# A change to a kernel

A Trainium2 kernel in Tile. Each change is traced through the code before it is run; then its result is given, and at the end why.

## The kernel

This version passes the check below. Parts that the changes do not touch are left out, as marked.

~~~python
from contextlib import ExitStack
import concourse.bass as bass
import concourse.tile as tile
from concourse import mybir
from concourse.masks import make_identity
from concourse._compat import with_exitstack
F32 = mybir.dt.float32
U32 = mybir.dt.uint32
BF16 = mybir.dt.bfloat16
AF = mybir.ActivationFunctionType
ALU = mybir.AluOpType
AX = mybir.AxisListType
PSUM = bass.MemoryType.PSUM
DRAM = bass.MemoryType.DRAM
P = 128
TOPK = 4
PER = P - 2
BIG = float(2**23)
@with_exitstack
def kernel_body(
    ctx: ExitStack,
    tc: tile.TileContext,
# ... lines 23 to 35 left out
):
    nc = tc.nc
    N, D = x.shape
    assert D == P
    T = -(-N // P)
    TAIL = N - (T - 1) * P
    KBS = [(k0, min(512, N - k0)) for k0 in range(0, N, 512)]
    NKB = len(KBS)
    GROUPS = [(t, min(t + 4, T)) for t in range(0, T, 4)]
    L0_RES = 5
    TAIL_RES = 6
    def width(t):
        return TAIL if t == T - 1 else P
    def cols(t):
        return slice(t * P, t * P + width(t))
    consts = ctx.enter_context(tc.tile_pool(name="consts", bufs=1))
    keep = ctx.enter_context(tc.tile_pool(name="keep", bufs=1))
    small = ctx.enter_context(tc.tile_pool(name="small", bufs=2))
    lay = ctx.enter_context(tc.tile_pool(name="lay", bufs=1))
    big = ctx.enter_context(tc.tile_pool(name="big", bufs=4))
    dram = ctx.enter_context(tc.tile_pool(name="dram", bufs=1, space=DRAM))
    ps_s = ctx.enter_context(tc.tile_pool(name="ps_s", bufs=2, space=PSUM))
    ps_a = ctx.enter_context(tc.tile_pool(name="ps_a", bufs=1, space=PSUM))
    def pin(ins):
        return tc.keep_in_program_order(ins)
    resident = {}
    pools = {}
    def chunk(i):
        if i in resident:
            return resident[i]
        if i >= T - pools["n"]:
            c = resident[i] = pools["res"].tile([P, N + 1], F32, name=f"res{i}")
        else:
            c = big.tile([P, N + 1], F32, name="chunk", tag="big")
        pin(nc.sync.dma_start(c[: width(i), :N], adjT[i * P : i * P + width(i), :]))
        if i == T - 1:
            pools["apart"] = True
        return c
    def last_rows():
        pools["apart"] = False
        for g in range(1, 4):
            pin(
                nc.sync.dma_start(
                    resident[T - 1][32 * g : 32 * g + TAIL, :N], adjT[(T - 1) * P :, :]
                )
            )
    def spread(y, queue):
        for g in range(1, 4):
            queue.dma_start(y[32 * g : 32 * g + TAIL, T - 1, :], y[:TAIL, T - 1, :])
    rows_open = ExitStack()
    res_rows = rows_open.enter_context(tc.tile_pool(name="rows", bufs=1))
    pools.update(res=res_rows, n=L0_RES)
    xs = keep.tile([P, T, D], F32, name="xs")
    nc.vector.memset(xs[:, T - 1, :], 0.0)
    pin(nc.sync.dma_start(xs[:, : T - 1, :], x[: (T - 1) * P, :].rearrange("(t p) f -> p t f", p=P)))
    FIRST = 4
    for i in range(FIRST):
        resident[i] = chunk(i)
        if i == 0:
            pin(nc.sync.dma_start(xs[:TAIL, T - 1, :], x[(T - 1) * P :, :]))
    ident = consts.tile([P, P], F32, name="ident")
    make_identity(nc, ident)
    ones = consts.tile([P, P], F32, name="ones")
    nc.vector.memset(ones, 1.0)
    ln_eps = consts.tile([P, 1], F32, name="ln_eps")
    nc.vector.memset(ln_eps, 1e-5)
    d2_eps = consts.tile([P, 1], F32, name="d2_eps")
    nc.vector.memset(d2_eps, 1e-10)
    def load_w(name, w):
        t = consts.tile([P, P], F32, name=name)
        nc.gpsimd.dma_start(t, w)
        return t
    def load_b(name, b):
        t = consts.tile([P, P], F32, name=name)
        nc.gpsimd.dma_start(t, bass.AP(tensor=b.tensor, offset=b.offset, ap=[[0, P], [1, P]]))
        return t
# ... lines 112 to 116 left out
    a_nat = consts.tile([P, 2], F32, name="a_nat")
# ... lines 118 to 121 left out
    ident_b = consts.tile([P, P], BF16, name="ident_b")
    nc.vector.tensor_copy(ident_b, ident)
    ones_b = consts.tile([P, P], BF16, name="ones_b")
    nc.vector.memset(ones_b, 1.0)
    node_id = consts.tile([P, T], F32, name="node_id")
    nc.gpsimd.iota(node_id, [[P, T]], base=0, channel_multiplier=1, allow_small_or_imprecise_dtypes=True)
    behind = consts.tile([P, T], F32, name="behind")
    nc.gpsimd.iota(behind[:, : T - 1], [[-P, T - 1]], base=N - P, channel_multiplier=0, allow_small_or_imprecise_dtypes=True)
    nc.vector.memset(behind[:, T - 1 :], 0.0)
    starts = consts.tile([P, T - 1], F32, name="starts")
    nc.gpsimd.iota(starts, [[PER, T - 1]], base=PER, channel_multiplier=0, allow_small_or_imprecise_dtypes=True)
    forty = consts.tile([P, 1], F32, name="forty")
    nc.vector.memset(forty, 40.0)
    zero = consts.tile([P, 2 * T], F32, name="zero")
    nc.vector.memset(zero, 0.0)
    tri = consts.tile([P, P], BF16, name="tri")
# ... lines 138 to 142 left out
    from_2 = consts.tile([P, P], F32, name="from_2")
    nc.gpsimd.iota(from_2, [[1, P]], base=-2, channel_multiplier=0, allow_small_or_imprecise_dtypes=True)
    tiles = consts.tile([P, T], F32, name="tiles")
    nc.gpsimd.iota(tiles, [[1, T]], base=0, channel_multiplier=0, allow_small_or_imprecise_dtypes=True)
    no_id = consts.tile([P, T], F32, name="no_id")
    no_r = consts.tile([P, T], F32, name="no_r")
    for v, base, fill in ((no_id, N - 1, 1e6), (no_r, N + 1, -1e5)):
        nc.gpsimd.affine_select(
            out=v, in_=zero[:, :T], pattern=[[-PER, T]], compare_op=ALU.is_ge, fill=fill, base=base, channel_multiplier=-1
        )
    nc.vector.memset(no_r[:2, :], -1e5)
    LAST = -(-(N - (T - 1) * PER + 3) // 16) * 16
    HALF = KBS[NKB // 2][0]
    table = dram.tile([P * (T - 1) + LAST, N + 1], F32, name="table")
    turn = [0]
    def evacuate(dst, src):
        turn[0] ^= 1
        if turn[0]:
            nc.vector.tensor_copy(dst, src)
        else:
            nc.scalar.copy(dst, src)
    def acc(b):
        return ps_a.tile([P, 512], F32, name=f"acc{b}")
    def warm(p, n):
        for _ in range(n):
            pin(
                nc.tensor.matmul(
                    p, ident_b, ident_b[:, None, :].to_broadcast([P, 4, P]), start=True, stop=True
                )
            )
    def span(g):
        return slice(GROUPS[g][0] * P, min(GROUPS[g][1] * P, N))
    def layernorm_relu(dst, g):
        t0, t1 = GROUPS[g]
        n = t1 - t0
        st = small.tile([P, 4, 6], F32, name="ln_st")
        mv = small.tile([P, 4, 2], F32, name="ln_mv")
        rs = small.tile([P, 4], F32, name="ln_rs")
        for t in range(t0, t1):
            nc.vector.bn_stats(st[:, t - t0, :], xs[:, t, :])
            nc.vector.bn_aggr(mv[:, t - t0, :], st[:, t - t0, :])
        root = nc.scalar.activation(rs[:, :n], mv[:, :n, 1], AF.Sqrt, bias=ln_eps)
        nc.vector.reciprocal(rs[:, :n], rs[:, :n])
        nm = small.tile([P, 4], F32, name="ln_nm")
        nc.vector.scalar_tensor_tensor(
            nm[:, :n], mv[:, :n, 0], -1.0, rs[:, :n], op0=ALU.mult, op1=ALU.mult
        )
        for t in range(t0, t1):
            o = t - t0
            nc.scalar.activation(
                dst[:, t, :],
                xs[:, t, :],
                AF.Relu,
                scale=rs[:, o : o + 1],
                bias=nm[:, o : o + 1],
            )
        return root
    def scale_nodes(dst, src, v, t0, t1):
        nc.vector.tensor_tensor(
            dst[:, t0:t1, :],
            src[:, t0:t1, :],
            v[:, t0:t1, None].to_broadcast([P, t1 - t0, D]),
            ALU.mult,
        )
    def inv_sqrt(name, v):
        r = small.tile([P, T], F32, name=name + "_s")
        nc.scalar.activation(r, v, AF.Sqrt)
        d = keep.tile([P, T], F32, name=name)
        nc.vector.reciprocal(d, r)
        return d
    def transposed(dst, src, g, copy=evacuate):
        t0, t1 = GROUPS[g]
        p = ps_s.tile([P, 512], F32, name="ps")
        for t in range(t0, t1):
            o = (t - t0) * P
            nc.tensor.transpose(
                p[:, o : o + width(t)], src[: width(t), t, :], ident[: width(t), : width(t)]
            )
        copy(dst[:, span(g)], p[:, : span(g).stop - span(g).start])
    def node_product(srcT, w, g, use, behind=False):
        t0, t1 = GROUPS[g]
        p = ps_s.tile([P, 4, P], F32, name="ps")
        for t in range(t0, t1):
            if w is None:
                nc.tensor.transpose(p[: width(t), t - t0, :], srcT[:, cols(t)], ident)
            else:
                mm = nc.tensor.matmul(
                    p[: width(t), t - t0, :], srcT[:, cols(t)], w, start=True, stop=True
                )
                if behind and t == t0:
                    pin(mm)
        for t in range(t0, t1):
            use(t, p[: width(t), t - t0, :])
    def aggregate(y, done, more=None, kept=0, back=1, first=1):
        out = [acc(b) for b in range(NKB)]
        last = T - pools["n"]
        def product(i, b):
            k0, n = KBS[b]
            r = slice(32 * (b % 4), 32 * (b % 4) + TAIL) if i == T - 1 else slice(0, P)
            nc.tensor.matmul(
                out[b][:, :n],
                y[r, i, :],
                chunk(i)[r, k0 : k0 + n],
                start=(i == 0),
                stop=(i == T - 2),
            )
        for i in range(last):
            if more is not None:
                more(i)
            resident[i] = chunk(i)
            if i > 2 and T - 1 in resident and pools["apart"]:
                last_rows()
            for b in range(NKB):
                product(i, b)
            if i < last - kept:
                del resident[i]
            if i >= back and (i - back) % 2 == 0:
                absent = [j for j in range(last, T) if j not in resident]
                for j in absent[: first if i == back else 1]:
                    chunk(j)
        if more is not None:
            for i in range(last, T):
                more(i)
        for b in range(NKB):
            product(T - 1, b)
        for b in range(NKB):
            for i in range(last, T - 1):
                product(i, b)
            if b:
                done(b - 1, out)
        done(NKB - 1, out)
    NG = len(GROUPS)
    degs = keep.tile([P, T], F32, name="degs")
    nc.vector.memset(degs, 1.0)
    l0 = ExitStack()
    res = l0.enter_context(tc.tile_pool(name="l0_res", bufs=1))
    sums = [ps_s.tile([P, 512], F32, name="ps") for _ in range(2)]
    h0 = lay.tile([P, T, D], F32, name="h0", tag="Z")
    h0T = lay.tile([P, N], F32, name="h0T", tag="T")
    y1 = lay.tile([P, T, D], F32, name="y1", tag="Y")
    hw2 = lay.tile([P, T, D], F32, name="hw2", tag="H")
    nc.vector.memset(y1[:, T - 1, :], 0.0)
    nc.vector.memset(hw2[:, T - 1, :], 0.0)
    def weighted(g, part):
        t0, t1 = GROUPS[g]
        if part == 0:
            p = acc(g % 2)
            for t in range(t0, t1):
                o = (t - t0) * P
                mm = nc.tensor.transpose(
                    p[:, o : o + width(t)], h0[: width(t), t, :], ident[: width(t), : width(t)]
                )
                if t == t0:
                    pin(mm)
            nc.scalar.copy(h0T[:, span(g)], p[:, : span(g).stop - span(g).start])
            return
        dst, w = ((y1, w1), (hw2, w2))[part - 1]
        p = acc(2 * part + g % 2)
        for t in range(t0, t1):
            o = (t - t0) * P
            mm = nc.tensor.matmul(
                p[: width(t), o : o + P], h0T[:, cols(t)], w, start=True, stop=True
            )
            if t == t0:
                pin(mm)
        for a, e, n in ((t0, min(t1, T - 1), P), (max(t0, T - 1), t1, TAIL)):
            if a < e:
                (nc.scalar.copy, nc.vector.tensor_copy)[part - 1](
                    dst[:n, a:e, :],
                    p[:n, (a - t0) * P : (e - t0) * P].rearrange("p (t f) -> p t f", f=P),
                )
    for g in range(NG):
        layernorm_relu(h0, g)
    for n_, i in enumerate([*range(T - 2), T - 1, T - 2]):
        c = chunk(i)
        w = width(i)
        if 3 <= n_ < 3 + 3 * NG:
            weighted((n_ - 3) // 3, (n_ - 3) % 3)
        for b, (k0, n) in enumerate(KBS):
            g = 32 * (b % 4)
            nc.tensor.matmul(
                sums[b // 4][g : g + 32, :n],
                ones[:w, :32],
# ... lines 326 to 329 left out
        if i < FIRST:
            del resident[i]
        if n_ >= T - 6:
            warm(acc(0), 3)
    sum_rows = lay.tile([P, 1024], F32, name="sum_rows", tag="U")
    for half, p0, p1 in ((0, 0, 128), (1, 0, 32 * (NKB - 5)), (1, 32 * (NKB - 5), 32 * (NKB - 4))):
        n = KBS[4 * half + p0 // 32][1]
        evacuate(sum_rows[p0:p1, 512 * half : 512 * half + n], sums[half][p0:p1, :n])
    for g0, g1 in [(0, 4)] + [(b, b + 1) for b in range(4, NKB)]:
        pd = acc(max(g0 - 3, 0))
        r0, r1 = 32 * (g0 % 4), 32 * (g0 % 4 + g1 - g0)
# ... lines 341 to 357 left out
    for t0, t1 in GROUPS:
        scale_nodes(y1, y1, dinv, t0, t1)
    spread(y1, nc.gpsimd)
    uT = lay.tile([P, N], F32, name="u1T", tag="U")
    z = lay.tile([P, T, D], F32, name="z", tag="Z")
    zT = lay.tile([P, N], F32, name="zT", tag="T")
    sq = keep.tile([P, T, 1], F32, name="sq")
    parts = [res.tile([P, 4, 4, 32], BF16, name=f"parts{i}") for i in range(2)]
    for v in parts:
        nc.vector.memset(v, 0.0)
    rest = res.tile([P, T, 2], F32, name="rest")
    sq_rows = res.tile([P, N], BF16, name="sq_rows")
    nc.vector.memset(z[:, T - 1, :], 0.0)
    def make_z(t, p):
        w = width(t)
        nc.vector.scalar_tensor_tensor(
            z[:w, t, :], p, dinv[:w, t : t + 1], b1[:w, :], op0=ALU.mult, op1=ALU.add
        )
    def to_z(g, s1):
        t0, t1 = GROUPS[g]
        k0, n = KBS[g]
# ... lines 379 to 382 left out
        for t in range(t0, t1):
            junk = small.tile([P, D], F32, name="junk")
# ... lines 385 to 390 left out
        def four(v):
            return v.to_broadcast([P, n, 4])
# ... lines 393 to 399 left out
        p = ps_s.tile([P, 512], F32, name="ps")
# ... lines 401 to 412 left out
    wgT = consts.tile([P, P], F32, name="wgT")
    wga = consts.tile([P, 2], F32, name="wga")
    rep = consts.tile([P, P], F32, name="rep")
    wrow = consts.tile([P, P], F32, name="wrow")
    p = ps_s.tile([P, 512], F32, name="ps")
    pin(nc.tensor.transpose(p[:, :P], wg, ident))
    nc.vector.tensor_copy(wgT, p[:, :P])
    p = ps_s.tile([P, 512], F32, name="ps")
    nc.tensor.matmul(p[:, :2], wgT, a_nat, start=True, stop=True)
    nc.vector.tensor_copy(wga, p[:, :2])
    nc.vector.tensor_scalar(rep, ones, wga[:, 1:2], None, op0=ALU.mult)
    nc.tensor.matmul(
        p[:, P : 2 * P], wga[:, 1:2].to_broadcast([P, P]), ident, start=True, stop=True
    )
    nc.vector.tensor_copy(wrow, p[:, P : 2 * P])
    top_v = res.tile([P, T, 8], F32, name="top_v")
    top_i = res.tile([P, T, 8], U32, name="top_i")
    LATE = T - 5
    strips = []
    nc.vector.memset(top_v[:, T - 1, :], 0.0)
    def strip(t):
        if t == LATE:
            i = T - L0_RES
            del resident[i]
            return res_rows.tile([P, N + 1], F32, name=f"strip{t}", tag=f"res{i}")[:, :N]
        if LATE < t < LATE + 3:
            return lay.tile([P, N], F32, name=f"strip{t}", tag="UZ"[t - LATE - 1])
        return big.tile([P, N + 1], F32, name="strip", tag="big")[:, :N]
    for t in range(T):
        w = width(t)
        s = strip(t)
        zz = [acc(b) for b in range(NKB)]
        for bs in (range(4), range(4, NKB)):
            for b in bs:
                k0, n = KBS[b]
                mm = nc.tensor.matmul(
                    zz[b][:w, :n], zT[:, cols(t)], zT[:, k0 : k0 + n], start=True, stop=False
                )
                if t == 1 and b == 0:
                    pin(mm)
            for b in bs:
                k0, n = KBS[b]
                g = 32 * (b % 4)
                nc.tensor.matmul(
                    zz[b][:w, :n],
                    ones_b[g : g + 3, :w],
                    sq_rows[g : g + 3, k0 : k0 + n],
                    start=False,
                    stop=True,
                )
                copied = nc.scalar.copy(s[:w, k0 : k0 + n], zz[b][:w, :n])
        strips.append(s)
        nc.vector.max(top_v[:w, t, :], s[:w, :])
        if t < LATE:
            nc.vector.max_index(top_i[:w, t, :], top_v[:w, t, :], s[:w, :])
# ... lines 468 to 470 left out
    near_u = res.tile([P, T, TOPK], U32, name="near_u")
    near_t = small.tile([P, T, TOPK], U32, name="near_t")
    def row_numbers(w, t0, t1):
        i, q, u = (v[:w, t0:t1, :TOPK] for v in (top_i, near_t, near_u))
        nc.vector.tensor_scalar(q, i, 7, None, op0=ALU.logical_shift_right)
        nc.vector.tensor_scalar(u, i, 127, None, op0=ALU.bitwise_and)
        nc.vector.scalar_tensor_tensor(u, u, float(T), q, op0=ALU.mult, op1=ALU.add)
    def find_last(t):
        w = width(t)
        pin(nc.vector.max_index(top_i[:w, t, :], top_v[:w, t, :], strips[t][:w, :]))
    sim = res.tile([P, T, TOPK], F32, name="sim")
    pin(
        nc.vector.scalar_tensor_tensor(
            sim, top_v[:, :, :TOPK], -2.0, sq.to_broadcast([P, T, TOPK]), op0=ALU.mult, op1=ALU.add
        )
    )
    pin(nc.vector.tensor_scalar(sim, sim, 0.0, None, op0=ALU.max))
    nc.scalar.activation(sim, sim, AF.Ln, bias=d2_eps)
    nc.scalar.activation(sim, sim, AF.Exp, scale=0.5)
    nc.scalar.activation(sim, sim, AF.Exp, scale=-0.5)
    row_numbers(P, 0, LATE)
    deg2 = small.tile([P, T, 1], F32, name="deg2")
    pin(nc.vector.tensor_reduce(deg2, sim, AX.X, ALU.add))
    deg2s = small.tile([P, T], F32, name="deg2s")
    pin(nc.vector.tensor_tensor(deg2s, deg2[:, :, 0], degs, ALU.add))
    dinv2 = keep.tile([P, T], F32, name="dinv2")
    nc.scalar.activation(deg2s, deg2s, AF.Ln)
    nc.scalar.activation(dinv2, deg2s, AF.Exp, scale=-0.5)
    warm(acc(5), 16)
    y2 = lay.tile([P, T, D], F32, name="y2", tag="Y")
    ydr = dram.tile([P * T, D], F32, name="ydr")
    for i in range(2):
        resident[i] = chunk(i)
    for t0, t1 in ((0, 9), (9, 17), (17, T)):
        for t in range(t0, t1):
            if t % 5 in (1, 3):
                scaled = nc.scalar.mul(y2[:, t, :], hw2[:, t, :], dinv2[:, t : t + 1])
            else:
                nc.vector.tensor_scalar(
                    y2[:, t, :], hw2[:, t, :], dinv2[:, t : t + 1], None, op0=ALU.mult
                )
        pin(
            nc.sync.dma_start(
                ydr.rearrange("(p t) f -> p t f", t=T)[:, t0:t1, :], y2[:, t0:t1, :]
            )
        )
# ... lines 517 to 520 left out
    row_numbers(P, LATE, T - 1)
    row_numbers(TAIL, T - 1, T)
    simd = res.tile([P, T, TOPK], F32, name="simd")
    nc.vector.tensor_tensor(
        simd, sim, dinv2[:, :, None].to_broadcast([P, T, TOPK]), ALU.mult
    )
    near_p = res.tile([P, 1], U32, name="near_p")
    simd_p = res.tile([P, 1], F32, name="simd_p")
    nc.vector.memset(near_p, 0)
    nc.vector.memset(simd_p, 0.0)
    for k in range(TOPK):
        for dst, src in ((near_p, near_u), (simd_p, simd)):
            nc.scalar.dma_start(dst[32 * k : 32 * k + TAIL, :], src[:TAIL, T - 1, k : k + 1])
    four_w = res.tile([P, 32], F32, name="four_w")
    nc.vector.tensor_tensor(four_w, ident[:, 0:32], ident[:, 32:64], ALU.add)
    nc.vector.tensor_tensor(four_w, four_w, ident[:, 64:96], ALU.add)
    nc.vector.tensor_tensor(four_w, four_w, ident[:, 96:128], ALU.add)
    def gathered(idx):
        g = res.tile([P, D], F32, name="gath", bufs=23)
        nc.gpsimd.indirect_dma_start(
            out=g[: idx.shape[0], :],
            out_offset=None,
            in_=ydr[:, :],
            in_offset=bass.IndirectOffsetOnAxis(ap=idx, axis=0),
        )
        return g
    def add_near(t, late=False):
        if t == T - 1:
            g = gathered(near_p)
            nc.vector.tensor_scalar(four_w, four_w, simd_p, None, op0=ALU.mult)
            p = ps_s.tile([P, 512], F32, name="ps")
            nc.tensor.matmul(p[:TAIL, :P], four_w[:, :TAIL], g, start=True, stop=True)
            nc.vector.tensor_tensor(xs[:TAIL, t, :], xs[:TAIL, t, :], p[:TAIL, :P], ALU.add)
            return
        for k in range(TOPK):
            g = gathered(near_u[:, t, k : k + 1])
            term = nc.vector.scalar_tensor_tensor(
                xs[:, t, :],
                g,
                simd[:, t, k : k + 1],
                xs[:, t, :],
                op0=ALU.mult,
                op1=ALU.add,
            )
            if late and k == 0:
                pin(term)
    def vec(name, n=T, dt=F32):
        return keep.tile([P, n], dt, name=name)
    u2T = lay.tile([P, N], F32, name="u2T", tag="U")
    h1 = lay.tile([P, T, D], F32, name="h1", tag="H")
    hT = lay.tile([P, N], F32, name="h1T", tag="T")
    row_all = lay.tile([P, N], F32, name="row_all", tag="Z")
    r_nat, c_nat = vec("r_nat"), vec("c_nat")
    nc.vector.memset(r_nat[:, T - 1 :], -1e30)
    nc.vector.memset(c_nat[:, T - 1 :], -1e30)
    def add_l0(t, p):
        w = width(t)
        nc.vector.scalar_tensor_tensor(
            xs[:w, t, :], p, dinv2[:w, t : t + 1], xs[:w, t, :], op0=ALU.mult, op1=ALU.add
        )
    def to_x1(g, s2):
        k0, n = KBS[g]
        nc.scalar.copy(u2T[:, k0 : k0 + n], s2[g][:, :n])
        node_product(u2T, None, g, add_l0)
    own = keep.tile([P, T, P], BF16, name="own")
    r_ps = []
    def terms(g):
        t0, t1 = GROUPS[g]
        k0, n = KBS[g]
        if not r_ps:
            r_ps.append(acc(0))
        transposed(hT, h1, g, nc.scalar.copy)
        p = ps_s.tile([P, 512], F32, name="ps")
        nc.tensor.matmul(p[:, :n], rep, hT[:, k0 : k0 + n], start=True, stop=True)
        nc.scalar.copy(row_all[:, k0 : k0 + n], p[:, :n])
        for t in range(t0, t1):
            nc.tensor.transpose(
                r_ps[0][: width(t), t : t + 1], row_all[:1, cols(t)], ident[:1, :1]
            )
        nc.vector.tensor_copy(r_nat[:, t0:t1], r_ps[0][:, t0:t1])
    def last_terms(g):
        t0, t1 = GROUPS[g]
        k0, n = KBS[g]
        prod = res.tile([P, 4, D], F32, name="prod")
        nc.vector.tensor_tensor(
            prod[:, : t1 - t0, :],
            h1[:, t0:t1, :],
            wrow[:, None, :].to_broadcast([P, t1 - t0, D]),
            ALU.mult,
        )
        e = min(t1, T - 1)
        nc.vector.tensor_reduce(r_nat[:, t0:e], prod[:, : e - t0, :], AX.X, ALU.add)
        if e < t1:
            nc.vector.tensor_reduce(
                r_nat[:TAIL, e:t1], prod[:TAIL, e - t0 : t1 - t0, :], AX.X, ALU.add
            )
        p = ps_s.tile([P, 512], F32, name="ps")
        for t in range(t0, t1):
            w = width(t)
            o = (t - t0) * P
            nc.tensor.transpose(
                p[:, o : o + w], r_nat[:w, t : t + 1].to_broadcast([w, P]), ident[:w, :w]
            )
        return nc.scalar.copy(row_all[:, k0 : k0 + n], p[:, :n])
    c_ps = []
    def column_terms(g):
        if not c_ps:
            c_ps.append(acc(1))
        for t in range(*GROUPS[g]):
            pin(
                nc.tensor.matmul(
                    c_ps[0][: width(t), t : t + 1], hT[:, cols(t)], wga[:, 0:1], start=True, stop=True
                )
            )
    def own_tiles(g, pool, eng=nc.vector):
        t0, t1 = GROUPS[g]
        for c0, c1, w in ((t0, min(t1, T - 1), P), (max(t0, T - 1), t1, TAIL)):
            n = c1 - c0
            if n <= 0:
                continue
            rows_ = row_all[:w, c0 * P : c0 * P + n * w].rearrange("p (t f) -> p t f", f=w)
            mine = r_nat[:w, c0:c1, None].to_broadcast([w, n, w])
            eq = pool.tile([P, 4, P], BF16, name="eq", tag="spare")[:w, :n, :w]
            pin(nc.vector.tensor_tensor(eq, rows_, mine, ALU.is_equal))
            eng.tensor_tensor(
                eq, eq, tri[:w, None, :w].to_broadcast([w, n, w]), ALU.mult
            )
            o = own[:w, c0:c1, :w]
            nc.vector.tensor_tensor(o, rows_, mine, ALU.is_le)
            eng.tensor_tensor(o, o, eq, ALU.subtract)
    late = {0: (15,), 1: (16,), 2: (17,), 3: (18, 19), 4: ()}
    def done_l0(g, s2):
        to_x1(g, s2)
        if g < NG - 1:
            layernorm_relu(h1, g)
            for t in late[g]:
                add_near(t, late=True)
        if 1 <= g < NG - 1:
            terms(g - 1)
        if g == NG - 1:
            last_terms(g - 1)
        if g > 2:
            column_terms(g - 3)
        if g in (2, 3):
            own_tiles(g - 2, res)
    for t in range(15):
        add_near(t)
    aggregate(y2, done_l0, lambda i: spread(y2, nc.sync) if i == 4 else None, kept=4, back=7)
    transposed(hT, h1, NG - 2, nc.scalar.copy)
    column_terms(NG - 3)
    for t in reversed(range(GROUPS[-1][0], T)):
        add_near(t, late=True)
    layernorm_relu(h1, NG - 1)
    last_row = last_terms(NG - 1)
    transposed(hT, h1, NG - 1, nc.scalar.copy)
    column_terms(NG - 2)
    with tc.issue_after(last_row.ins):
        tables = nc.scalar.preload_act_table_set("natural_log_exp_and_others")
    l0.close()
    l1 = ExitStack()
    flags = l1.enter_context(tc.tile_pool(name="l1_flags", bufs=3))
    spare = l1.enter_context(tc.tile_pool(name="l1_spare", bufs=1))
    row_turn = [0]
    def rowtile(name):
        i = row_turn[0]
        row_turn[0] = (i + 1) % L0_RES
        return res_rows.tile([P, N + 1], F32, name=name, tag=f"res{T - L0_RES + i}")
    cnt, cn, rs_ps = (acc(2), acc(3)), acc(4), acc(5)
    def node_max(name, v, p):
        hi = small.tile([P, 1], F32, name="hi_n")
        nc.vector.tensor_reduce(hi, v, AX.X, ALU.max)
        nc.tensor.matmul(p, hi.to_broadcast([P, P]), ident, start=True, stop=True)
        top = vec(name, 1)
        nc.vector.tensor_reduce(top, p, AX.X, ALU.max)
        return top
    rmax = node_max("rmax", r_nat, r_ps[0][:, 256:384])
    r_n = vec("r_n")
    nc.vector.tensor_scalar(r_n, r_nat, rmax, None, op0=ALU.subtract)
    w_n = vec("w_n")
    with tc.issue_after(tables.ins):
        nc.scalar.activation(w_n, r_n, AF.Exp, scale=0.01)
    id_ps = acc(0)
    later = vec("later")
    nc.vector.memset(later[:, T - 1 :], 0.0)
    rank = vec("rank")
    nc.vector.memset(rank[:, T - 1 :], 0.0)
    seen = lay.tile([P, N], BF16, name="seen", tag="H")
    tot = [ps_s.tile([P, 512], F32, name="ps") for _ in range(2)]
    QUARTER = N // 4
    SPLIT = QUARTER // 2
    assert N % 4 == 0
    def tiles_before(q, n):
        m = q.shape[1]
        ge = spare.tile([P, m, n, T - 1], F32, name=f"ge{n}", tag="spare")
        nc.vector.tensor_tensor(
            ge,
            q[:, :, :, None].to_broadcast([P, m, n, T - 1]),
            starts[:, None, None, :].to_broadcast([P, m, n, T - 1]),
            ALU.is_ge,
        )
        qt = small.tile([P, m, n], F32, name="qt", bufs=1)
        nc.vector.tensor_reduce(qt, ge, AX.X, ALU.add)
        return qt
    def place(t):
        w = width(t)
        rt = r_nat[:w, t : t + 1]
        a, e = t * P, t * P + w
        def count(mask, c0, c1, first):
            b = c0 // 512
            g = 32 * (b % 4)
            nc.tensor.matmul(
                cnt[b // 4][g : g + 32, c0 - 512 * b : c1 - 512 * b],
                ones_b[:w, :32],
                mask,
                start=(t == 0 and first),
                stop=(c1 == e and c1 in (512 * b + 512, N)),
            )
        count(own[:w, t, :w], a, e, True)
        if e < N:
            mk = flags.tile([P, N], BF16, name="mask")
            if t in (2, 6):
                nc.vector.tensor_scalar(
                    mk[:w, e:],
                    row_all[:w, e:],
                    rt,
                    0.0,
                    op0=ALU.is_le,
                    op1=ALU.add,
                    accum_out=later[:w, t : t + 1],
                )
            else:
                nc.vector.tensor_scalar(mk[:w, e:], row_all[:w, e:], rt, None, op0=ALU.is_le)
                nc.scalar.activation(
                    seen[:w, e:], mk[:w, e:], AF.Copy, accum_out=later[:w, t : t + 1]
                )
            for b, (k0, n) in enumerate(KBS):
                c0, c1 = max(e, k0), k0 + n
                if c0 < c1:
                    count(mk[:w, c0:c1], c0, c1, k0 > a)
    def places_of(b):
        t0, t1 = GROUPS[b]
        n = KBS[b][1]
        g = 32 * (b % 4)
        mine = spare.tile([P, 512], F32, name="mine", bufs=2)
        nc.vector.tensor_copy(mine[g : g + 1, :n], cnt[b // 4][g : g + 1, :n])
        for t in range(t0, t1):
            w = width(t)
            o = (t - t0) * P
            nc.tensor.matmul(
                cn[:w, t : t + 1],
                mine[g : g + 1, o : o + w],
                ones[g : g + 1, :1],
                start=True,
                stop=True,
            )
        nc.vector.tensor_tensor(
            later[:, t0:t1], behind[:, t0:t1], later[:, t0:t1], ALU.subtract
        )
        for c0, c1, w in ((t0, min(t1, T - 1), P), (max(t0, T - 1), t1, TAIL)):
            if c0 < c1:
                nc.vector.tensor_tensor(
                    rank[:w, c0:c1], cn[:w, c0:c1], later[:w, c0:c1], ALU.add
                )
        m = t1 - t0
        eng = nc.vector if b == NG - 1 else nc.gpsimd
        qt = tiles_before(rank[:, t0:t1, None], 1)
        at = small.tile([P, 4], F32, name="at")
# ... lines 788 to 790 left out
        hot = spare.tile([P, 4, P], F32, name="hot", tag="mine", bufs=2)
# ... lines 792 to 797 left out
        put = spare.tile([P, 4, 3, T], F32, name="put")
# ... lines 799 to 803 left out
        )
        for c, v in enumerate((node_id, r_n)):
            eng.tensor_tensor(
                put[:, :m, c, :],
# ... lines 808 to 811 left out
        for t in range(t0, t1):
            w = width(t)
            for o, c0, c in ((id_ps, 2, 0), (rs_ps, 0, 1)):
                nc.tensor.matmul(
                    o[: P - c0, :T],
                    hot[:w, t - t0, c0:],
                    put[:w, t - t0, c, :],
                    start=(t == 0),
                    stop=(t == T - 1),
                )
    here = sorted(resident)
    todo = here + [t for t in range(T) if t not in resident]
    assert len(here) == 4 + L0_RES
    def total_chunk(t, n):
        if t in resident:
            return resident.pop(t)
        if n < 2 or n > 10:
            tag = "YU"[n % 2]
            c = lay.tile([P, N], F32, name="chunk" + tag, tag=tag)
        elif n < 6:
            c = big.tile([P, N + 1], F32, name="chunk", tag="big")
        else:
            c = rowtile("chunk")
        w = width(t)
        pin(nc.sync.dma_start(c[:w, :N], adjT[t * P : t * P + w, :]))
        return c
    def total(x_):
        t = todo[x_]
        w = width(t)
        c = early.pop(t, None) or total_chunk(t, x_ - len(here))
        for half in range(2):
            for g in range(4):
                k0 = QUARTER * g + SPLIT * half
                n = (SPLIT, QUARTER - SPLIT)[half]
                nc.tensor.matmul(
                    tot[half][32 * g : 32 * g + 32, :n],
                    w_n[:w, t : t + 1].to_broadcast([w, 32]),
# ... lines 849 to 853 left out
    def node_terms():
        column_terms(NG - 1)
        nc.vector.tensor_copy(c_nat[:, : T - 1], c_ps[0][:, : T - 1])
        nc.vector.tensor_copy(c_nat[:TAIL, T - 1 :], c_ps[0][:TAIL, T - 1 : T])
        cmax = node_max("cmax", c_nat, c_ps[0][:, 384:512])
        nc.vector.tensor_scalar(cmx, cmax, rmax, -1.0, op0=ALU.add, op1=ALU.mult)
        c_n = vec("c_n")
        nc.vector.tensor_scalar(c_n, c_nat, rmax, None, op0=ALU.add)
        nc.vector.tensor_scalar(hb, c_n, 0.0, -0.495, op0=ALU.max, op1=ALU.mult)
        nc.scalar.activation(s_n, c_n, AF.Exp, scale=0.99)
        nc.scalar.activation(sig, hb, AF.Exp)
    cmx = vec("cmx", 1)
    s_n, sig, hb = vec("s_n"), vec("sig"), vec("hb")
    done = 0
    for t in range(T):
        place(t)
        if t % 4 == 3 or t == T - 1:
            places_of(t // 4)
        if t in (2, 5, 8, 11):
            own_tiles(2 + t // 3, spare, nc.gpsimd)
        if t == 16:
            node_terms()
        if 1 <= t <= len(here) + 4 or t in (15, 16, 18, 20):
            total(done)
            done += 1
    moving = []
    def row_place():
        m = big.tile([P, N + 1], F32, name="mov", tag="big")
        moving.append(m)
        return m
    first = row_place()
    nc.gpsimd.memset(first[0:1, :N], 0.0)
    nc.gpsimd.memset(first[:, N : N + 1], 0.0)
    nc.gpsimd.memset(first[0:1, N : N + 1], 1.0)
    for x_ in range(done, T):
        total(x_)
    assert not resident
    sg = lay.tile([P, N], BF16, name="sg", tag="H")
    signs = vec("signs")
    nc.vector.memset(signs[:, T - 1 :], 0.0)
    def signs_of(t):
        w = width(t)
        pin(
            nc.scalar.activation(
                sg[:w, :],
                row_all[:w, :],
                AF.Sign,
                bias=c_nat[:w, t : t + 1],
                accum_out=signs[:w, t : t + 1],
            )
        )
    for t in range(4):
        signs_of(t)
    src_u, rs = vec("src_u", dt=U32), vec("rs")
    nc.vector.tensor_tensor(src_u[:PER, :], id_ps[:PER, :T], no_id[:PER, :], ALU.add)
    def fetch(t):
        m = moving[t] if t < len(moving) else row_place()
        if t:
            pin(nc.vector.memset(m[:, N : N + 1], 0.0))
        nc.gpsimd.indirect_dma_start(
            out=m[2:, :N],
            out_offset=None,
            in_=adjT[:, :],
            in_offset=bass.IndirectOffsetOnAxis(ap=src_u[:PER, t : t + 1], axis=0),
            bounds_check=N - 1,
            oob_is_err=False,
        )
    for t in range(3):
        fetch(t)
    nc.vector.tensor_tensor(rs, rs_ps[:, :T], no_r, ALU.add)
    tots = spare.tile([P, QUARTER], F32, name="tots", tag="spare")
    for half in range(2):
# ... lines 926 to 928 left out
    for g in range(4):
        nc.sync.dma_start(
            first[1:2, QUARTER * g : QUARTER * (g + 1)], tots[32 * g : 32 * g + 1, :]
        )
    wk = vec("wk")
    nc.vector.scalar_tensor_tensor(wk, degs, 0.0, w_n, op0=ALU.not_equal, op1=ALU.mult)
    pw, nw, kn = vec("pw"), vec("nw"), vec("kn")
    nc.scalar.activation(pw, rs, AF.Exp)
    nc.scalar.activation(nw, rs, AF.Exp, scale=0.01)
    nc.vector.tensor_scalar(kn, rs, cmx, None, op0=ALU.max)
    nc.scalar.activation(kn, kn, AF.Exp, scale=-0.99)
    nc.vector.tensor_scalar(pw, pw, pick[:, 0:1], None, op0=ALU.add)
    nc.vector.tensor_scalar(nw, nw, -1.0, pick[:, 1:2], op0=ALU.mult, op1=ALU.add)
    wt = lay.tile([P, T, P], F32, name="wt", tag="U")
    nc.vector.tensor_copy(wt[:, :, 0], pw)
    nc.vector.tensor_copy(wt[:, :, 1], nw)
    def weights(g):
        t0, t1 = GROUPS[g]
        p = ps_s.tile([P, 512], F32, name="ps")
        for t in range(t0, t1):
            o = (t - t0) * P
            mm = nc.tensor.matmul(
                p[:, o : o + P],
                kn[:, t : t + 1].to_broadcast([P, P]),
                ident,
                start=True,
                stop=True,
            )
            if t == t0:
                pin(mm)
        for t in range(t0, t1):
            o = (t - t0) * P
# ... lines 961 to 968 left out
    xw = lay.tile([P, T, D], F32, name="xw", tag="Y")
    def keep_xw(t, p):
        nc.vector.tensor_copy(xw[: width(t), t, :], p)
    q = keep.tile([P, T, 2], F32, name="q")
    hi_u, lo_u = vec("hi_u", dt=U32), vec("lo_u", dt=U32)
    def row_places():
        nc.vector.tensor_scalar(q[:, :, 0], signs, 0.5, N / 2 - 0.25, op0=ALU.mult, op1=ALU.add)
        nc.vector.tensor_scalar(q[:, :, 0], q[:, :, 0], BIG, None, op0=ALU.add)
        nc.vector.tensor_scalar(q[:, :, 0], q[:, :, 0], -BIG, None, op0=ALU.add)
        nc.vector.tensor_scalar(q[:, :, 1], q[:, :, 0], -1.0, None, op0=ALU.add)
        qt = tiles_before(q, 2)
        nc.vector.scalar_tensor_tensor(q, qt, 2.0, q, op0=ALU.mult, op1=ALU.add)
        nc.vector.tensor_scalar(hi_u, q[:, :, 0], 2.0, None, op0=ALU.add)
        nc.vector.tensor_scalar(lo_u, q[:, :, 1], 2.0, None, op0=ALU.add)
    EKBS = KBS[:-1] + [(KBS[-1][0], KBS[-1][1] + 1)]
# ... lines 984 to 988 left out
        for b, (k0, n) in enumerate(EKBS):
# ... lines 990 to 1009 left out
    pin(nc.vector.tensor_scalar(row_all, row_all, rmax, 0.99, op0=ALU.subtract, op1=ALU.mult))
    pin(nc.scalar.activation(row_all, row_all, AF.Exp, bias=forty))
# ... lines 1012 to 1018 left out
    fin = l1.enter_context(tc.tile_pool(name="l1_fin", bufs=1))
    py = [acc(b) for b in range(NKB)]
    rows, factors = {}, {}
    def fetch_rows(t):
        w = width(t)
        lo = big.tile([P, N + 1], F32, name="lo", tag="big")
        hi = fin.tile([P, N + 1], F32, name="hi", bufs=6)
        for dst, idx in ((lo, lo_u), (hi, hi_u)):
            nc.gpsimd.indirect_dma_start(
                out=dst[:w, :],
                out_offset=None,
                in_=table[:, :],
                in_offset=bass.IndirectOffsetOnAxis(ap=idx[:w, t : t + 1], axis=0),
            )
        rows[t] = lo, hi
    def interpolation(ts):
        n = len(ts)
        v = small.tile([P, 2, 5], F32, name="lam", bufs=3)
# ... lines 1037 to 1057 left out
    def parts_of(t):
        return [slice(0, HALF), slice(HALF, N)] if t in (0, T - 2) else [slice(0, N)]
# ... lines 1060 to 1086 left out
        for b, (k0, n) in enumerate(KBS):
# ... lines 1088 to 1096 left out
    before = []
# ... lines 1098 to 1109 left out
    pools.update(res=tl.enter_context(tc.tile_pool(name="t_res", bufs=1)), n=TAIL_RES)
    yT = lay.tile([P, N], F32, name="yT", tag="U")
    attended = lay.tile([P, T, D], F32, name="attended", tag="Y")
    for b, (k0, n) in enumerate(KBS):
        evacuate(yT[:, k0 : k0 + n], py[b][:, :n])
    def attend(t, p):
        w = width(t)
        nc.vector.tensor_scalar(attended[:w, t, :], p, wk[:w, t : t + 1], None, op0=ALU.mult)
        if t == T - 1:
            spread(attended, nc.gpsimd)
    def ahead(step, lead):
        def more(i):
            if i == 0:
                for g in range(min(lead + 1, NG)):
                    step(g)
            elif i % 4 == 0 and i // 4 + lead < NG:
                step(i // 4 + lead)
        return more
    rdeg = keep.tile([P, T], F32, name="rdeg")
    nc.vector.tensor_scalar(rdeg, degs, 1.0, None, op0=ALU.max)
    nc.vector.reciprocal(rdeg, rdeg)
    u3T = lay.tile([P, N], F32, name="u3T", tag="U")
    h2 = lay.tile([P, T, D], F32, name="h2", tag="H")
    h2T = lay.tile([P, N], F32, name="h2T", tag="T")
    def add_x(t, p):
        w = width(t)
        nc.vector.tensor_tensor(xs[:w, t, :], p, xs[:w, t, :], ALU.add)
    def to_h2(g, s3):
        k0, n = KBS[g]
        evacuate(u3T[:, k0 : k0 + n], s3[g][:, :n])
        node_product(u3T, None, g, add_x)
        layernorm_relu(h2, g)
        if g == NG - 1:
            spread(h2, nc.gpsimd)
    aggregate(
        attended, to_h2, ahead(lambda g: node_product(yT, None, g, attend), 1), back=3, first=3
    )
    def own(i):
        if i % 2 == 0 and 4 <= i < 4 + 2 * NG:
            g = (i - 4) // 2
            transposed(h2T, h2, g)
            node_product(h2T, ws, g, add_x)
    u4T = lay.tile([P, N], F32, name="u4T", tag="U")
    h3 = lay.tile([P, T, D], F32, name="h3", tag="Y")
    def add_l2(t, p):
        w = width(t)
        nc.vector.scalar_tensor_tensor(
            xs[:w, t, :], p, rdeg[:w, t : t + 1], xs[:w, t, :], op0=ALU.mult, op1=ALU.add
        )
    def to_h3(g, s4):
        k0, n = KBS[g]
        evacuate(u4T[:, k0 : k0 + n], s4[g][:, :n])
        node_product(u4T, wn, g, add_l2)
        layernorm_relu(h3, g)
        if g == NG - 1:
            spread(h3, nc.gpsimd)
    aggregate(h2, to_h3, own)
    u5T = lay.tile([P, N], F32, name="u5T", tag="Z")
    def add_l3(t, p):
        w = width(t)
        r = small.tile([P, D], F32, name="l3")
# ... lines 1171 to 1182 left out
    def to_out(g, s5):
        k0, n = KBS[g]
        evacuate(u5T[:, k0 : k0 + n], s5[g][:, :n])
        node_product(u5T, w3, g, add_l3)
    aggregate(h3, to_out)
_INS = [
# ... lines 1189 to 1201 left out
def kernel(**inputs):
# ... lines 1203 to 1209 left out
    for name in _INS:
# ... lines 1211 to 1213 left out
        args.append(
            nc.dram_tensor(
# ... lines 1216 to 1218 left out
    o = nc.dram_tensor(
# ... lines 1220 to 1226 left out
~~~

## The check

Each version is built for the chip and then run in the instruction-level simulator with its race detector on. The run must end, and the outputs must be finite and agree with the reference within bounds. A version can fail by a data race, a semaphore race, a deadlock, NaN or inf, wrong values, a read of memory that it has not written, or a refusal by the build. The simulator fills memory that was never written with NaN and refuses most reads of bytes that still belong to an earlier tile. Tile gives a tile its slot at its first write; tiles of one tag take their slots in the order in which the code first writes them, while other ready work may be reordered; a deadlock over slots is found when the kernel is built. The race detector takes semaphore waits and drains, with what follows from them, as order. Queue order serves between TensorE's matmuls and transposes, except in the row-tile case below; on another engine it does not order a compute instruction's write after an earlier compute instruction's read, whatever the distance. It also counts as data races, when nothing orders them, two engines on one PSUM bank and 32-partition quadrant, reads included; two matmuls from different row tiles of one tiling mode into one bank and quadrant; and two Pool instructions in which different Q7 cores both read or both write the same 16 partitions, the cores being counted from each operand's start partition. A wait on an engine's compute instruction covers its earlier compute instructions. Most reads of SBUF or PSUM bytes last written under another tensor's name are refused, padding included.

## Change 1, to the kernel above

~~~diff
--- before.py
+++ after.py
@@ -233,19 +233,52 @@
                     pin(mm)
         for t in range(t0, t1):
             use(t, p[: width(t), t - t0, :])
+    def chunk_product(out, y, i, b, c):
+        k0, n = KBS[b]
+        r = slice(32 * (b % 4), 32 * (b % 4) + TAIL) if i == T - 1 else slice(0, P)
+        nc.tensor.matmul(
+            out[b][:, :n], y[r, i, :], c[r, k0 : k0 + n], start=(i == 0), stop=(i == T - 2)
+        )
+    HB = NKB // 2
+    MID = KBS[HB][0]
+    MT = MID // P
+    def half_chunk(i, h):
+        c = big.tile([P, N + 1], F32, name="chunk", tag="big")
+        fill_half(c, i, h)
+        return c
+    def fill_half(c, i, h):
+        k = slice(h * MID, (MID, N)[h])
+        pin(nc.sync.dma_start(c[: width(i), k], adjT[i * P : i * P + width(i), k]))
+    def aggregate_halves(y, done, more, kept, ahead):
+        out = [acc(b) for b in range(NKB)]
+        last = T - pools["n"]
+        for h in range(2):
+            banks = range(HB * h, HB + HB * h)
+            for i in range(last):
+                more(h, i)
+                c = ahead.pop(i, None) or half_chunk(i, h)
+                for b in banks:
+                    chunk_product(out, y, i, b, c)
+                if h and i >= last - kept:
+                    resident[i] = c
+                if h and not i:
+                    done(HB - 1, out)
+            if h:
+                for i in range(last - kept, last):
+                    fill_half(resident[i], i, 0)
+            for b in banks:
+                chunk_product(out, y, T - 1, b, chunk(T - 1))
+            for b in banks:
+                for i in range(last, T - 1):
+                    chunk_product(out, y, i, b, chunk(i))
+                if b > HB * h:
+                    done(b - 1, out)
+        done(NKB - 1, out)
     def aggregate(y, done, more=None, kept=0, back=1, first=1):
         out = [acc(b) for b in range(NKB)]
         last = T - pools["n"]
         def product(i, b):
-            k0, n = KBS[b]
-            r = slice(32 * (b % 4), 32 * (b % 4) + TAIL) if i == T - 1 else slice(0, P)
-            nc.tensor.matmul(
-                out[b][:, :n],
-                y[r, i, :],
-                chunk(i)[r, k0 : k0 + n],
-                start=(i == 0),
-                stop=(i == T - 2),
-            )
+            chunk_product(out, y, i, b, chunk(i))
         for i in range(last):
             if more is not None:
                 more(i)
@@ -499,8 +532,7 @@
     warm(acc(5), 16)
     y2 = lay.tile([P, T, D], F32, name="y2", tag="Y")
     ydr = dram.tile([P * T, D], F32, name="ydr")
-    for i in range(2):
-        resident[i] = chunk(i)
+    ahead_l0 = {i: half_chunk(i, 0) for i in range(2)}
     for t0, t1 in ((0, 9), (9, 17), (17, T)):
         for t in range(t0, t1):
             if t % 5 in (1, 3):
@@ -648,24 +680,84 @@
             o = own[:w, c0:c1, :w]
             nc.vector.tensor_tensor(o, rows_, mine, ALU.is_le)
             eng.tensor_tensor(o, o, eq, ALU.subtract)
-    late = {0: (15,), 1: (16,), 2: (17,), 3: (18, 19), 4: ()}
+    later, after = vec("later"), vec("after")
+    nc.vector.memset(later[:, MT - 1 :], 0.0)
+    nc.gpsimd.tensor_copy(after, behind)
+    cnt = []
+    def count(mask, c0, c1, first, t):
+        b = c0 // 512
+        g = 32 * (b % 4)
+        if not cnt:
+            cnt.append(acc(2))
+        nc.tensor.matmul(
+            cnt[b // 4][g : g + 32, c0 - 512 * b : c1 - 512 * b],
+            ones_b[: width(t), :32],
+            mask,
+            start=(t == 0 and first),
+            stop=(c1 == t * P + width(t) and c1 in (512 * b + 512, N)),
+        )
+    def count_all(mk, a, e, t):
+        for b, (k0, n) in enumerate(KBS):
+            c0, c1 = max(a, k0), min(k0 + n, e)
+            if c0 < c1:
+                count(mk[:, c0 - a : c1 - a], c0, c1, k0 > t * P, t)
+    early_masks = []
+    def place_early(t):
+        if not early_masks:
+            early_masks.append(res.tile([P, N], BF16, name="early_masks", tag="sq_rows"))
+        count(own[:, t, :], t * P, t * P + P, True, t)
+        a = t * P + P
+        if a < MID:
+            o = (MID - P) * (t % 2)
+            mk = early_masks[0][:, o : o + MID - a]
+            nc.vector.tensor_scalar(
+                mk,
+                row_all[:, a:MID],
+                r_nat[:, t : t + 1],
+                0.0,
+                op0=ALU.is_le,
+                op1=ALU.add,
+                accum_out=later[:, t : t + 1],
+            )
+            count_all(mk, a, MID, t)
     def done_l0(g, s2):
         to_x1(g, s2)
         if g < NG - 1:
             layernorm_relu(h1, g)
-            for t in late[g]:
-                add_near(t, late=True)
-        if 1 <= g < NG - 1:
+        if g == NG - 2:
             terms(g - 1)
         if g == NG - 1:
             last_terms(g - 1)
-        if g > 2:
-            column_terms(g - 3)
-        if g in (2, 3):
-            own_tiles(g - 2, res)
-    for t in range(15):
+            column_terms(2)
+    def between(h, i):
+        if not h:
+            if i == 4:
+                spread(y2, nc.sync)
+            if i == 7:
+                chunk(T - L0_RES)
+            return
+        if i in (3, 5, 7):
+            add_near(MT + (i - 3) // 2, late=True)
+            terms((i - 3) // 2)
+        if i in (5, 7, 9):
+            own_tiles((i - 5) // 2, res)
+        if i == 9:
+            add_near(MT + 3, late=True)
+        if 9 <= i < 15:
+            place_early(2 * (i - 9))
+            place_early(2 * (i - 9) + 1)
+        if i in (11, 13, 15):
+            add_near(MT + 4 + (i - 11) // 2, late=True)
+        if i in (14, 15):
+            column_terms(i - 14)
+        if i == 16:
+            nc.vector.tensor_tensor(
+                after[:, :MT], behind[:, :MT], later[:, :MT], ALU.subtract
+            )
+            add_near(MT + 7, late=True)
+    for t in range(MT):
         add_near(t)
-    aggregate(y2, done_l0, lambda i: spread(y2, nc.sync) if i == 4 else None, kept=4, back=7)
+    aggregate_halves(y2, done_l0, between, 4, ahead_l0)
     transposed(hT, h1, NG - 2, nc.scalar.copy)
     column_terms(NG - 3)
     for t in reversed(range(GROUPS[-1][0], T)):
@@ -685,7 +777,8 @@
         i = row_turn[0]
         row_turn[0] = (i + 1) % L0_RES
         return res_rows.tile([P, N + 1], F32, name=name, tag=f"res{T - L0_RES + i}")
-    cnt, cn, rs_ps = (acc(2), acc(3)), acc(4), acc(5)
+    cnt.append(acc(3))
+    cn, rs_ps = acc(4), acc(5)
     def node_max(name, v, p):
         hi = small.tile([P, 1], F32, name="hi_n")
         nc.vector.tensor_reduce(hi, v, AX.X, ALU.max)
@@ -700,8 +793,6 @@
     with tc.issue_after(tables.ins):
         nc.scalar.activation(w_n, r_n, AF.Exp, scale=0.01)
     id_ps = acc(0)
-    later = vec("later")
-    nc.vector.memset(later[:, T - 1 :], 0.0)
     rank = vec("rank")
     nc.vector.memset(rank[:, T - 1 :], 0.0)
     seen = lay.tile([P, N], BF16, name="seen", tag="H")
@@ -724,39 +815,17 @@
     def place(t):
         w = width(t)
         rt = r_nat[:w, t : t + 1]
-        a, e = t * P, t * P + w
-        def count(mask, c0, c1, first):
-            b = c0 // 512
-            g = 32 * (b % 4)
-            nc.tensor.matmul(
-                cnt[b // 4][g : g + 32, c0 - 512 * b : c1 - 512 * b],
-                ones_b[:w, :32],
-                mask,
-                start=(t == 0 and first),
-                stop=(c1 == e and c1 in (512 * b + 512, N)),
-            )
-        count(own[:w, t, :w], a, e, True)
+        e = t * P + w
+        if t >= MT:
+            count(own[:w, t, :w], t * P, e, True, t)
+        e = max(e, MID)
         if e < N:
-            mk = flags.tile([P, N], BF16, name="mask")
-            if t in (2, 6):
-                nc.vector.tensor_scalar(
-                    mk[:w, e:],
-                    row_all[:w, e:],
-                    rt,
-                    0.0,
-                    op0=ALU.is_le,
-                    op1=ALU.add,
-                    accum_out=later[:w, t : t + 1],
-                )
-            else:
-                nc.vector.tensor_scalar(mk[:w, e:], row_all[:w, e:], rt, None, op0=ALU.is_le)
-                nc.scalar.activation(
-                    seen[:w, e:], mk[:w, e:], AF.Copy, accum_out=later[:w, t : t + 1]
-                )
-            for b, (k0, n) in enumerate(KBS):
-                c0, c1 = max(e, k0), k0 + n
-                if c0 < c1:
-                    count(mk[:w, c0:c1], c0, c1, k0 > a)
+            mk = flags.tile([P, N - MID], BF16, name="mask")[:w, : N - e]
+            nc.vector.tensor_scalar(mk, row_all[:w, e:], rt, None, op0=ALU.is_le)
+            nc.scalar.activation(
+                seen[:w, e:], mk, AF.Copy, accum_out=later[:w, t : t + 1]
+            )
+            count_all(mk, e, N, t)
     def places_of(b):
         t0, t1 = GROUPS[b]
         n = KBS[b][1]
@@ -774,7 +843,7 @@
                 stop=True,
             )
         nc.vector.tensor_tensor(
-            later[:, t0:t1], behind[:, t0:t1], later[:, t0:t1], ALU.subtract
+            later[:, t0:t1], after[:, t0:t1], later[:, t0:t1], ALU.subtract
         )
         for c0, c1, w in ((t0, min(t1, T - 1), P), (max(t0, T - 1), t1, TAIL)):
             if c0 < c1:
@@ -869,8 +938,8 @@
         place(t)
         if t % 4 == 3 or t == T - 1:
             places_of(t // 4)
-        if t in (2, 5, 8, 11):
-            own_tiles(2 + t // 3, spare, nc.gpsimd)
+        if t in (1, 4, 7):
+            own_tiles(3 + t // 3, spare, nc.gpsimd)
         if t == 16:
             node_terms()
         if 1 <= t <= len(here) + 4 or t in (15, 16, 18, 20):
@@ -882,7 +951,7 @@
         moving.append(m)
         return m
     first = row_place()
-    nc.gpsimd.memset(first[0:1, :N], 0.0)
+    pin(nc.gpsimd.memset(first[0:1, :N], 0.0))
     nc.gpsimd.memset(first[:, N : N + 1], 0.0)
     nc.gpsimd.memset(first[0:1, N : N + 1], 1.0)
     for x_ in range(done, T):
~~~

### Trace

1. Hunks in order.
- H1: adds `chunk_product`, `HB`, `MID`, `MT`, `half_chunk`, `fill_half`, `aggregate_halves`; touches tag "big" (bufs=4), PSUM acc0..acc5, `resident`.
- H2: the two prefetched chunks become half chunks in `ahead_l0`.
- H3: `later` and new `after` move up; `count`, `place_early` (tag "sq_rows", acc2), `done_l0`, `between`.
- H4: `cnt.append(acc(3))`.
- H5: old `later` removed.
- H6: `place` starts at `max(e, MID)`, narrower mask.
- H7: `places_of` reads `after`.
- H8: `own_tiles` for groups 3, 4, 5 at t = 1, 4, 7.
- H9: one `pin` on a GpSimd memset.

2. Sizes. The old `late` has keys 0..4 for `g < NG - 1`, so NG = 6, NKB = 6. The old `place` loop calls `total` for t in 1..13 and 15, 16, 18, 20 (17 calls); `(17, T)`; `own_tiles(2 + 11 // 3)` = group 5. `sum_rows` treats bank 5 apart, so it is short. TAIL ≤ 32 (replicated at 32·g). `between` has `i == 16`, which needs last ≥ 17, so T ≥ 22. Group 5 and bank 5 share an index, T ≤ 24. The old `add_near` covers 0..19 and then 20..T-1. `len(here) == 9`. T = 22 gives N = 2688 + TAIL, last = 17; HB = 3, MID = 1536, MT = 12. The exact N is not printed; the steps below take T = 22.

3. `resident` on entry. The strip at `t == LATE` deletes `resident[T-5]`; T-4..T-1 stay. `between(0, 7)` calls `chunk(T - L0_RES)`, which reloads it as `res{T-5}`, as the old `absent` code did at `back=7`. The row copies of tile T-1 at partitions 32, 64, 96: the old loop calls `last_rows()` only if `pools["apart"]`; the earlier aggregate (lines left out near `to_z`) would have cleared it, and tile T-1 is not reloaded. `aggregate_halves` has no `last_rows`. The call of the first aggregate is not printed; `spread(y1, ...)` precedes it, and `aggregate` calls `last_rows()` at i = 3 with T-1 resident, so the rows are written.

4. Half chunks. h=0 writes columns 0:1536 and banks 0..2 read 0:1536. h=1 writes 1536:N, banks 3..5 read it. `ahead.pop` empties at h=0, i = 0, 1, so h=1 loads afresh. Kept tiles i = 13..16 hold all four "big" slots and get `fill_half(..., 0)`, so `total` later reads fully written rows. Count: 4 + 5 = 9 matches the assert. Each bank starts at i = 0 and stops at T-2.

5. acc2 slot. `out[2]` is read by `done(2)` at h=1, i=0. `cnt[0] = acc(2)` is first written at h=1, i=9. The order is after release; no cycle. `r_ps = acc(0)` first written at i=3 after `done(0)`; `c_ps = acc(1)` at i=14 after `done(1)`. `cnt[1] = acc(3)` is created after `done(3)`. These slots close.

6. Does `xs` hold its near terms before each `layernorm_relu`? Groups 0..2 need t 0..11: `for t in range(MT)`. Groups 3, 4 need 12..19: i=3, 5, 7 give 12, 13, 14; i=9 gives 15; i=11, 13, 15 give 16, 17, 18; i=16 gives 19. `done(3)`, `done(4)` come after the loop. All present.

7. `terms`: groups 0, 1, 2 at i = 3, 5, 7; group 3 at g = 4; `last_terms(4)` at g = 5. `terms` copies `r_ps[0][:, t0:t1]`, full-width tiles only, all written. `column_terms`: 0, 1 at i = 14, 15; 2 at g = 5; then NG-3 = 3, NG-2 = 4, 5 in `node_terms`. `hT` for each is written earlier. `own_tiles` 0..2 at i = 5, 7, 9, and at i=9 it precedes `place_early(0)`. Groups 3, 4, 5 at t = 1, 4, 7, before `place(12)`, `place(16)`, `place(20)`.

8. `eq` with tag "spare" in `res` is as before. `early_masks` has tag "sq_rows", same shape and dtype as `sq_rows`, whose last reader is the strip loop; it takes that slot at its first write. Range: o = 1408 for odd t; t=1 writes 1408 + 1536 - 256 = 2688 ≤ N for N ≥ 2689. t=0 writes 0:1408. In bounds. `count_all` reads `mk[:, c0 - a : c1 - a]`, only freshly written bytes. t=11: a = 1536, no mask.

9. PSUM flags of `cnt[0]`. Column blocks 0, 1, 2 sit in quadrants 0, 1, 2 of acc2, block 3 in quadrant 3. At t=0: `count(own, 0, 128, True)` starts quadrant 0; then c0 = 128, `k0 > 0` false, no start; the Trainium skill, PSUM page, says first_mm clears the bits over the whole bank on that quadrant, so columns 128:512 overwrite. Blocks 1, 2 start at t=0 in `place_early`. In `place(0)`, e = 1536: blocks 3, 4, 5 start with k0 > 0. Block 3's start clears only quadrant 3, so quadrants 0..2 keep their sums; the same page warns that a second start in one bank and quadrant, while a group is still open there, makes that group lose its partial sum, and none occurs. All masks start at partition 0, so one row tile. `places_of(0)` reads quadrant 0 while PE writes quadrant 3 of one tile; Tile serialises same-bank pairs of two engines in a tensor, and the quadrants differ.

10. `later` and `after`. The memset covers columns 11 onward, including column 11 (no early mask) and T-1. Columns 0..10 are written by `accum_out` at i = 9..14. At i=16 `after[:, :12] = behind - later`. `after[:, 12:]` comes from the GpSimd copy, SBUF to SBUF, both starting at partition 0; its Pool neighbours are DMA issues and gathers, with dependencies under Tile. `behind` is fully written. Then `place(t)` rewrites `later[:, t]` through ScalarE `accum_out`. Question: does it overwrite or add to the early count? The old code wrote it into never-written columns and passed with NaN fill, so the output is overwritten, not added. For t<12: final = behind - early - late, equal to the old behind - count over e:N. The write follows the read at i=16 across engines, a dependency Tile tracks on the tile.

11. Mask shape: for t<12, N - e = N - MID; later smaller. `seen[:w, e:]` matches. t = T-1 has e = N, skipped, memset value 0 used.

12. Slots and pins. `seen` (tag H) needs `h1` released: as before. `l0.close()` follows all `early_masks` use. Pinned order: h=1 DMA of chunk i+k waits on a "big" slot freed by matmuls of earlier i, all earlier in program order; pinned `add_near` terms and `column_terms` depend only on earlier lines. `h1` (tag H) first written at `done(0)` needs `hw2` released, read only by the `y2` scaling. `row_all` (tag Z) waits on strip tiles read by `find_last`, earlier. The pinned memset on `first` needs a "big" slot; the kept chunks and then the four "big" chunks of `total_chunk` are consumed by `total` at t ≤ 16, earlier in program order. No cycle is seen. Space: `after` adds under 100 bytes; masks shrink.

13. Removed: the VectorE accumulate branch at t in (2, 6) and, for the `y2` aggregation only, the `absent` reload; both are replaced, no hand waits existed.

14. Weighing. No certain fault is found. The riskiest new access is `place_early` accumulating into acc2 while `place(0)` later starts quadrant 3 of that bank; `first = k0 > t * P` with `t == 0` confines each start to one per quadrant. Remaining risks are a slot deadlock through pinned order and unprinted lines. The forecast is a pass.

Verdict before the run: it passes the check (chance of passing: 70 in 100).

### Result

The version passed the check.

## Why change 1 passed

A near version read memory that it had not written, or went out of bounds:

~~~text
RuntimeError: Attempt to read data for sbuf tensor later_1708 (id: 182) accessed memory that's partially uninitialized
~~~

From that version to this one:

~~~diff
--- before.py
+++ after.py
@@ -682,5 +682,5 @@
             eng.tensor_tensor(o, o, eq, ALU.subtract)
     later, after = vec("later"), vec("after")
-    nc.vector.memset(later[:, T - 1 :], 0.0)
+    nc.vector.memset(later[:, MT - 1 :], 0.0)
     nc.gpsimd.tensor_copy(after, behind)
     cnt = []
~~~

The exposed read is the new subtraction in `between` at `i == 16`, which takes `later[:, :MT]`, all `MT` columns. Before it, `place_early(t)` writes `later[:, t : t + 1]` through `accum_out` only under `if a < MID`, with `a = t * P + P`. Since `MT = MID // P`, the tile `t = MT - 1` has `a = MID`, gets no early mask, and its column is never written there. The line `nc.vector.memset(later[:, MT - 1 :], 0.0)` covers that column, and zero is the right count, because no columns lie between the end of that tile and `MID`.

The near version kept the old range `later[:, T - 1 :]`, which left column `MT - 1` unwritten. Its run stopped on `later_1708` being "partially uninitialized"; the message names no instruction, but in the printed code that subtraction is the only read of column `MT - 1` before `place` writes it. The old range sufficed before the change because `place(t)` wrote every column below `T - 1` ahead of `places_of`. The rule comes from the code and the message: for most reads, this one included, every byte read must be written first. On a chip, stale bytes would likely enter `after` and then `rank` (not run).

The trace in hindsight. Step 10 decided it: the memset covers column 11, which has no early mask. Step 14 named acc2 as the riskiest access; the near run points to `later`. Step 5 holds, its "no cycle" included, since the version built and ran to the end. Step 9, "`k0 > 0` false, no start", holds. Step 2 left T at 22..24; its figures for step 8 assume T = 22 or more. Step 3 rested on the unprinted first `aggregate` call, and step 10's overwrite claim on the passing code; the pass settles both, and the slot doubt of steps 12 and 14, for the check only.

To carry over. When a read of a per-tile vector such as `later[:, :MT]` is moved ahead of its old writers, list each column's new writer and test the guard (`if a < MID`) at the last tile; a skipped column must be written before that read or left out of it, and here the memset range was widened.
